# A change to a kernel

A Trainium2 kernel in raw Bass. Each change is traced through the code before it is run; then its result is given, and at the end why.

## The inputs

The reference program's inputs, by name, type and shape:

~~~text
x: float32 [8, 1024, 512]
condB_zX: float32 [8]
condB_zY: float32 [8]
condB_zR: float32 [8]
itok_B_0_2: int32 [8]
itok_B_0_7: int32 [8]
itok_B_0_6: int32 [8]
L1_cond_W1: float32 [512, 128]
L1_cond_b1: float32 [128]
L1_cond_v: float32 [128]
L2_cond_weight: float32 [8, 512, 512]
L2_cond_bias: float32 [8, 512]
L3_cond_down_w: float32 [8, 512, 128]
L3_cond_down_b: float32 [8, 128]
L3_cond_up_w: float32 [8, 128, 512]
L3_cond_up_b: float32 [8, 512]
L3_cond_ln_g: float32 [8, 512]
L3_cond_ln_b: float32 [8, 512]
~~~

## The kernel

This version passes the check below. Parts that the changes do not touch are left out, as marked.

~~~python
from contextlib import ExitStack
import numpy as np
import concourse.bass as bass
from concourse import mybir
F32 = mybir.dt.float32
F32R = mybir.dt.float32r
I32 = mybir.dt.int32
ALU = mybir.AluOpType
ACT = mybir.ActivationFunctionType
AX = mybir.AxisListType
P = 128
BIG = -1.0e30
EPS = 1e-5
TABLE = 4
Z_X, Z_Y, CENTRE, MINUS_R = range(TABLE)
def wait_past(eng, sem, count):
    if isinstance(count, int) and count <= 0:
        return
    eng.wait_ge(sem, count)
class Chain:
    def __init__(self, sem, per_batch):
        self.sem, self.per_batch, self.n = sem, per_batch, 0
# ... lines 23 to 30 left out
def build(nc, x, condB_zX, condB_zY, condB_zR, itok_B_0_2, itok_B_0_7, itok_B_0_6,
          L1_W1, L1_b1, L1_v, L2_w, L2_b, L3_dw, L3_db, L3_uw, L3_ub, L3_g, L3_b, out):
    B, S, D = x.shape
    A = L1_W1.shape[1]
    NJ = S // P
    KD = D // P
    NC = NJ // 2
# ... lines 38 to 42 left out
    YB, XB, OB = 3, 2, 4
    EDGE = 32
    with ExitStack() as ctx:
# ... lines 46 to 49 left out
        def sem(name):
            return ctx.enter_context(nc.semaphore(name))
        ident = sb("ident", [P, P])
# ... lines 53 to 57 left out
        raw3 = sb("raw3", [P, 3, B])
        iota_i = sb("iota_i", [P, NJ], I32)
        table = sb("table", [P, TABLE, B])
        xn = sb("xn", [P, NC, 2, D + 2])
        xu = sb("xu", [P, NC, 2, D])
        xd = sb("xd", [P, 2, 2, D])
# ... lines 64 to 80 left out
        wn_wd = sb("wn_wd", [P, KD + 1, D])
        wn = wn_wd[:, 0:KD, :]
        wd = wn_wd[:, KD, :].rearrange("p (k a) -> p k a", a=P)
        w_diagonal = wn_wd[:, :, :].rearrange("p k h -> p (k h)").rearrange("p (k h) -> p k h", h=D + P)[:, :, 0:P]
        wth = sb("wth", [P, KD, D], F32R)
        wtl = sb("wtl", [P, KD, D], F32R)
        vh = sb("vh", [P, KD, P], F32R)
        vl = sb("vl", [P, KD, P], F32R)
        wu = sb("wu", [P, D])
        wuh = sb("wuh", [P, 2, D], F32R)
        wul = sb("wul", [P, 2, D], F32R)
# ... lines 92 to 94 left out
        g_row = sb("g_row", [P, 2, D])
        start_row = sb("start_row", [P, 2, D])
        rest_row = sb("rest_row", [P, 2, D])
        up_row = sb("up_row", [P, D])
        zf = x2f[:, 0, :]
        zh = sb("zh", [P, S], F32R)
        zl = sb("zl", [P, S], F32R)
        x3 = sb("x3", [P, XB, D])
        o_sb = sb("o_sb", [P, OB, D])
# ... lines 104 to 108 left out
        ends = zh[0:2 * EDGE, :].rearrange("p (j m) -> p j m", m=P)
        edge_parts = zl[0:2 * EDGE, 0:D]
# ... lines 111 to 117 left out
        ys = [ps(f"y{i}", D) for i in range(YB)]
        NF = 5
        front_ps = ctx.enter_context(nc.psum_tensor("front_ps", [P, NF, 512], F32))
        pair_a = front_ps[:, 0:2, :].rearrange("p b n -> p (b n)")
        pair_b = front_ps[:, 2:4, :].rearrange("p b n -> p (b n)")
        cbank = front_ps[:, 4, :]
        hidden_ps = (cbank, pair_a[:, 0:512])
        scalars = pair_a[:, 0:3 * B]
# ... lines 126 to 131 stand in the diff
        GROUP_BANK = ((0, 1, 2), (3, 4, 2))
        GROUP_ORDER = (2, 0, 1)
        NG = len(GROUPS)
        off = [0]
        def cols(n):
            off[0] += n
            return small[:, off[0] - n:off[0]]
# ... lines 139 to 153 left out
        rows_taken = sem("rows_taken")
        const_made = sem("const_made")
        table_made = sem("table_made")
# ... lines 157 to 161 left out
        rows_seeded = sem("rows_seeded")
        sides_added = sem("sides_added")
        squared = sem("squared")
        rows_filled = sem("rows_filled")
# ... lines 166 to 183 left out
        x1t_ready = sem("x1t_ready")
# ... lines 185 to 203 left out
        x2h_ready = sem("x2h_ready")
        x2l_ready = sem("x2l_ready")
        wn_ready = sem("wn_ready")
        v_ps = sem("v_ps")
        vh_ready = sem("vh_ready")
        vl_ready = sem("vl_ready")
        bz_ps = sem("bz_ps")
# ... lines 211 to 216 stand in the diff
        g_loaded = [sem(f"g_loaded{q}") for q in range(2)]
        z_ps = sem("z_ps")
        zf_ready = sem("zf_ready")
        zl_ready = sem("zl_ready")
        y_ps = sem("y_ps")
        y_seeded = sem("y_seeded")
        x3_ready = sem("x3_ready")
# ... lines 224 to 233 left out
        dve_setup = sem("dve_setup")
        pool_own = sem("pool_own")
        x_loaded = [sem(f"x_loaded{c}") for c in range(NC)]
        above_loaded = [sem(f"above_loaded{c}") for c in range(NC)]
        below_added = [sem(f"below_added{c}") for c in range(NC)]
        base_stored = [sem(f"base_stored{i}") for i in range(XB)]
        stored = [sem(f"stored{i}") for i in range(OB)]
        LAST, FIRST_LAST = B - 1, 2
        CONST_DMAS, SCALAR_DMAS, EDGE_DMAS, CONST_MADE = 3, 3, 4, 3
        ABOVE_DMAS = [4] + [1] * (NC - 1)
        BELOW_DMAS = [1] * (NC - 1) + [4]
        def bank(b, t):
            return ys[(NJ * b + t) % YB]
        def half(h):
            return slice(h * HALF, (h + 1) * HALF)
        def blk(j):
            return slice(j * P, (j + 1) * P)
        def run(opening, first, steady, last):
            opening()
            first()
            for b in range(B - 2):
                steady(b, b + 1, b + 2, 1 - b % 2)
            steady(B - 2, B - 1, None, 1)
# ... lines 257 to 261 left out
        def _(sp):
            def col(a):
                return a.rearrange("(p o) -> p o", o=1)
            def load_first(c):
                r0 = c * 2 * P
                sp.dma_start(xn[:, c, :, 1:D + 1], x[0:1, r0:r0 + 2 * P, :].rearrange(
                    "b (j p) d -> p (b j) d", p=P)).then_inc(x_loaded[c], 16)
            def load_constants():
                sp.dma_start(w1[:, :, :], L1_W1.rearrange("(k p) a -> p k a", p=P)).then_inc(const_in, 16)
                sp.dma_start(b1_col[:, :], col(L1_b1)).then_inc(const_in, 16)
                sp.dma_start(v_col[:, :], col(L1_v)).then_inc(const_in, 16)
            def load_above(n, c):
                r0, size = c * 2 * P, 2 * P
                if n > 1:
                    sp.wait_ge(l0_done, NC * (n - 1) + c + 1)
                def get(dst, lo, hi):
# ... lines 278 to 282 left out
                    sp.dma_start(dst, src).then_inc(above_loaded[c], 16)
# ... lines 284 to 290 left out
            def load_own(n, c):
                r0 = c * 2 * P
                sp.wait_ge(l0_done, NC * (n - 1) + c + 1)
                sp.dma_start(xn[:, c, :, 1:D + 1], x[bass.ds(n, 1), r0:r0 + 2 * P, :].rearrange(
                    "b (j p) d -> p (b j) d", p=P)).then_inc(x_loaded[c], 16)
            def token(tok, n, count):
                return sp.value_load(tok.rearrange("(o b) -> o b", o=1)[:, bass.ds(n, 1)],
                                     min_val=0, max_val=count - 1)
# ... lines 299 to 304 stand in the diff
                    sp.dma_start(dst, a[bass.ds(token_value, 1), :].to_broadcast([P, D])).then_inc(row_loaded, 16)
                wait_past(sp, start_ready, n)
                wait_past(sp, rest_ready, n)
                fetch(up_row[:, :], L3_ub, profile)
                wait_past(sp, y_seeded, NJ * (n - 1))
                fetch(start_row[:, n % 2, :], L2_b, subject)
                wait_past(sp, x3_ready, NJ * (n - 1))
                fetch(rest_row[:, n % 2, :], L3_b, profile)
                wait_past(sp, wul_ready, n)
                sp.dma_start(wu[:, :], L3_uw[bass.ds(profile, 1), :, :].rearrange("s p h -> p (s h)")
# ... lines 315 to 321 stand in the diff
                sp.dma_start(wd, L3_dw[bass.ds(profile, 1), :, :].rearrange(
                    "s (k p) h -> p (s k) h", p=P)).then_inc(wt_loaded, 16)
                sp.dma_start(b_col[:, :], L2_b[bass.ds(subject, 1), :].rearrange(
                    "s (k p) -> p (s k)", p=P), allow_slow_non_contiguous=True).then_inc(wt_loaded, 16)
                wait_past(sp, bz_ready, n)
                sp.dma_start(bd_col[:, :], L3_db[bass.ds(profile, 1), :].rearrange("s p -> p s")
                             ).then_inc(wt_loaded, 16)
            def load_scale(n):
                profile = tokens[n][1]
                wait_past(sp, y_free, NJ * (n - 1))
                sp.dma_start(g_row[:, n % 2, :], L3_g[bass.ds(profile, 1), :].to_broadcast([P, D])
                             ).then_inc(g_loaded[n % 2], 16)
            def load_mask(n):
                kind = tokens[n][2]
                sp.wait_ge(const_made, 2)
                wait_past(sp, al_ready, n)
                sp.dma_start(mask[:, :], masks[:, bass.ds(kind, 1), :].rearrange("p o m -> p (o m)")
                             ).then_inc(mask_loaded, 16)
            def load_next(m, c):
                if m + 1 < B:
                    load_above(m + 1, c)
                    load_own(m + 1, c)
            def opening():
# ... lines 345 to 351 left out
                load_tokens(0)
# ... lines 353 to 362 left out
                load_tokens(1)
            def first():
                load_rows(1)
                load_scale(1)
                load_next(1, 0)
                load_mask(1)
                load_linear(1)
# ... lines 370 to 376 stand in the diff
                    load_scale(m)
                    load_next(m, 0)
                    load_mask(m)
                    load_linear(m)
# ... lines 381 to 388 stand in the diff
        @block.gpsimd
        def _(pool):
            own = [0]
            def link(ins):
                own[0] += 1
                ins.then_inc(pool_own, 1)
                pool.wait_ge(pool_own, own[0])
            def diagonals():
                link(pool.memset(strip, 0.0))
# ... lines 398 to 400 left out
                for part in range(2):
                    for side in range(2):
                        column = ends_f[:, :, side * (P - 1)]
                        ins = pool.affine_select(
                            out=column, in_=column, compare_op=ALU.not_equal, fill=1.0,
                            base=-EDGE * part - side * NJ, pattern=[[-1, NJ]], channel_multiplier=1)
                        if part + side < 2:
                            link(ins)
                ins.then_inc(ends_made, 1)
                pool.wait_ge(ends_made, 1)
                link(pool.memset(ident[:, :], 0.0))
                pool.affine_select(out=ident[:, :], in_=ident[:, :], compare_op=ALU.not_equal, fill=1.0,
                                   base=0, pattern=[[-1, P]], channel_multiplier=1).then_inc(const_made, 1)
            def constants():
                link(pool.memset(masks[:, :, :], 0.0))
                for kind, (op, sign) in enumerate(((ALU.is_ge, 1), (ALU.is_ge, -1), (ALU.not_equal, 1))):
                    own_block = masks[:, kind, 0:P]
                    link(pool.affine_select(out=own_block, in_=own_block, compare_op=op, fill=BIG,
                                            base=0, pattern=[[-sign, P]], channel_multiplier=sign))
                for kind, (op, sign) in enumerate(((ALU.is_gt, 1), (ALU.is_gt, -1), (ALU.not_equal, 1))):
                    pairs = masks[:, kind, P:P + NB].rearrange("p (a b) -> p a b", b=NJ)
                    link(pool.affine_select(out=pairs, in_=pairs, compare_op=op, fill=BIG, base=0,
                                            pattern=[[sign, NJ], [-sign, NJ]], channel_multiplier=0))
                count = [masks[:, kind, P + NB:MASK] for kind in range(3)]
                link(pool.iota(iota_i[:, :], pattern=[[P, NJ]], base=1, channel_multiplier=1))
                link(pool.tensor_copy(count[0], iota_i[:, :]))
                link(pool.tensor_scalar(count[1], count[0], -1.0, float(S + 1), ALU.mult, ALU.add))
                pool.memset(count[2], float(S - 1)).then_inc(const_made, 1)
                pool.memset(minus_half[:, :], -0.5).then_inc(const_made, 1)
            def add_below(m, c):
# ... lines 431 to 439 left out
                if c == NC - 1:
# ... lines 441 to 446 left out
            def left_and_right(m, c):
                pool.wait_ge(halo, NC * m + c + 1)
                wait_past(pool, l0_done, NC * m + c - 1)
                pool.tensor_tensor(xd[:, c % 2, :, :], xn[:, c, :, 0:D], xn[:, c, :, 2:D + 2],
# ... lines 451 to 455 left out
            def rest_difference(n):
                pool.wait_ge(row_loaded, 48 * n + 48)
                row = rest_row[:, n % 2, :]
                pool.tensor_tensor(row, row, up_row[:, :], ALU.subtract).then_inc(rest_ready, 1)
# ... lines 460 to 464 left out
            def finish(b, t):
                pool.wait_ge(scaled, NJ * b + t + 1)
                pool.wait_ge(base_stored[t % XB], 16 * (NJ // XB * b + t // XB) + 32)
                pool.dma_start(out[bass.ds(b, 1), blk(t), :].rearrange("b p d -> p (b d)"),
                               o_sb[:, t % OB, :], accum_op=ALU.add).then_inc(stored[t % OB], 16)
            def rest_up(n, q):
                pool.wait_ge(wuh_ready, n + 1)
                pool.tensor_tensor(wul[:, q, :], wu[:, :], wuh[:, q, :].bitcast(F32),
                                   ALU.subtract).then_inc(wul_ready, 1)
            def rest_x2(n, q, k):
                pool.wait_ge(x2h_ready, KD * n + k + 1)
                pool.wait_ge(x2s, NG * (KD * n + k + 1))
                pool.tensor_tensor(x2l[q][:, k, :], x2f[:, k % 2, :], x2h[q][:, k, :].bitcast(F32),
                                   ALU.subtract).then_inc(x2l_ready, 1)
# ... lines 479 to 553 left out
        def _(pe):
            mm = pe.matmul
            def split_product(dst, parts, first, last):
                for q, (lhs, rhs) in enumerate(parts):
                    ins = mm(dst, lhs, rhs, start=first and q == 0, stop=last and q == len(parts) - 1,
                             skip_group_check=True)
                return ins
            def transpose_x1(n, q, c):
# ... lines 562 to 569 stand in the diff
                        ins = pe.transpose(pair[:, k * 2 * P + j * P:k * 2 * P + (j + 1) * P],
                                           x1[q][:, k, 2 * c + j, :], ident[:, :])
                ins.then_inc(xt_ps, 1)
            def fill(bank):
                pe.wait_ge(edges_clear, 1)
                mm(bank, filler[:, 0:P], filler, start=True, stop=True).then_inc(rows_filled, 1)
            def keep_warm():
                pe.wait_ge(edges_clear, 1)
                mm(pair_b[:, 0:512], filler[:, 0:P], filler, start=True, stop=True)
            def spread_scalars():
                pe.wait_ge(scalars_in, 16 * SCALAR_DMAS)
# ... lines 581 to 591 stand in the diff
                mm(row_ps[t], ends[:, t, :], edge_parts, start=False, stop=True, skip_group_check=True
                   ).then_inc(rows_summed, 1)
            def score_hidden(n, q, h):
                pe.wait_ge(x1t_ready, NC * n + 2 * h + 2)
                if n == 0:
                    pe.wait_ge(const_in, 16 * CONST_DMAS)
# ... lines 598 to 604 stand in the diff
                ins.then_inc(h_ps, 1)
            def spread_scores(n, h):
                pe.wait_ge(th_ready, 2 * n + h + 1)
                pe.wait_ge(x1t_ready, NC * n + 3)
                mm(pair_b[:, half(h)], v_col[:, 0:1].to_broadcast([P, P]), th[:, half(h)], start=True, stop=True
                   ).then_inc(sc_ps, 1)
            def scores_by_row(n):
                pe.wait_ge(th_ready, 2 * n + 2)
                for j in range(NJ):
                    ins = mm(SN[:, j:j + 1], th[:, blk(j)], v_col[:, :], start=True, stop=True)
                ins.then_inc(sn_ps, 1)
            def down_through_w(n):
                pe.wait_ge(wn_ready, n + 1)
                pe.wait_ge(th_ready, 2 * n + 2)
                for hb in range(KD):
                    for ob in range(KD):
                        ins = mm(pair_a[:, blk(hb)], wn[:, ob, blk(hb)], wd[:, ob, :],
                                 start=ob == 0, stop=ob == KD - 1)
                ins.then_inc(v_ps, 1)
                for ob in range(KD):
                    ins = mm(BZ, wd[:, ob, :], b_col[:, ob:ob + 1], start=ob == 0, stop=ob == KD - 1)
                ins.then_inc(bz_ps, 1)
            def block_sums(n):
# ... lines 628 to 630 left out
                mm(ZG, ones[:, :], E_ROW, start=True, stop=True).then_inc(g_ps, 1)
            def transpose_w(n, part):
                if part == 0:
                    pe.wait_ge(x2s, KD * NG * (n + 1))
                for hb in W_PARTS[part]:
                    if hb == 3:
                        pe.wait_ge(zf_ready, 4 * n + 4)
                    for ob in range(KD):
                        ins = pe.transpose(w_ps[part][:, (hb - W_PARTS[part][0]) * D + ob * P:
# ... lines 640 to 645 stand in the diff
                pe.wait_ge(bz_ready, n + 1)
                for j in range(4 * h, 4 * h + 4):
                    ins = pe.transpose(pair_a[:, blk(j)], pn[:, blk(j)], ident[:, :])
                ins.then_inc(pt_ps, 1)
            def transpose_alpha(n):
                pe.wait_ge(al_ready, n + 1)
                pe.wait_ge(sb_read, 2 * n + 2)
                for j in range(NJ):
                    ins = pe.transpose(pair_b[:, blk(j)], AL[:, j:j + 1].to_broadcast([P, P]), ident[:, :])
                ins.then_inc(al_ps, 1)
            def pool_blocks(n, q, k, groups):
                for g in groups:
# ... lines 658 to 667 left out
                    for j in range(j0, j1):
                        o = (j - j0) * (P + 1)
                        ins = mm(front_ps[:, GROUP_BANK[k % 2][g], o:o + P + 1], x1[q][:, k, j, :],
# ... lines 671 to 679 left out
                            pe.wait_ge(x2l_ready, KD * n + k + 1)
                        ins = split_product(pair_a[:, half(h)], (
                            (vh[:, k, :], x2h[q][:, k, half(h)]), (vl[:, k, :], x2h[q][:, k, half(h)]),
                            (vh[:, k, :], x2l[q][:, k, half(h)])), k == 0, k == KD - 1)
                    if k == KD - 1:
                        ins.then_inc(z_ps, 1)
            def linear(b, q, t):
# ... lines 687 to 694 stand in the diff
                ins.then_inc(y_ps, 1)
            def adapter_up(b, q, t):
                y = bank(b, t)
                pe.wait_ge(x3_ready, NJ * b + t + 1)
                if t == 0:
                    pe.wait_ge(wul_ready, b + 1)
                if t % (NJ // 2) == 0:
                    pe.wait_ge(zl_ready, 2 * b + t // (NJ // 2) + 1)
                ins = split_product(y[:, :], (
                    (zh[:, blk(t)], wuh[:, q, :]), (zh[:, blk(t)], wul[:, q, :]),
                    (zl[:, blk(t)], wuh[:, q, :])), False, True)
                ins.then_inc(u_ps, 1)
            def opening():
                keep_warm()
                fill(ys[0][:, :])
                spread_scalars()
                keep_warm()
# ... lines 712 to 727 stand in the diff
                score_hidden(0, 0, 1)
# ... lines 729 to 736 stand in the diff
                transpose_alpha(0)
                pool_blocks(0, 0, 0, (1,))
                pool_blocks(0, 0, 0, (0,))
# ... lines 740 to 753 stand in the diff
                linear(0, 0, 1)
                adapter_up(0, 0, 0)
                transpose_x1(1, 1, 2)
                transpose_x1(1, 1, 3)
                score_hidden(1, 1, 0)
                score_hidden(1, 1, 1)
                spread_scores(1, 0)
# ... lines 761 to 831 left out
        def _(act):
            def copy(dst, src):
                return act.activation(dst, src, ACT.Identity)
            def reflect(m, c):
                act.wait_ge(x_loaded[c], 16 * m + 16)
                copy(xn[:, c, :, 0:D + 2:D + 1], xn[:, c, :, 2:D:D - 3]).then_inc(halo, 1)
# ... lines 838 to 850 left out
            def scale_edges():
                act.wait_ge(table_made, 1)
                act.wait_ge(edges_in, 16 * EDGE_DMAS)
                zy = table[0:EDGE, Z_Y, 0:1]
                act.activation(edges_y, edges, ACT.Identity, scale=zy).then_inc(edges_scaled, 1)
                act.activation(edge_parts[0:EDGE, :], edges, ACT.Identity, scale=zy).then_inc(edges_split, 1)
            def square(c):
                act.wait_ge(x_loaded[c], 16)
# ... lines 859 to 864 stand in the diff
                for j in range(2):
                    act.activation(row_ps[2 * c + j], xd[:, c % 2, j, :], ACT.Identity,
                                   scale=scalar(Z_X, 0)).then_inc(rows_seeded, 1)
            def centre(m, c):
                act.wait_ge(around, NC * (m - 1) + c + 1)
                act.activation(xd[:, c % 2, :, :], xn[:, c, :, 1:D + 1], ACT.Identity,
                               bias=scalar(CENTRE, m), scale=scalar(MINUS_R, m)
                               ).then_inc(c_done, 1)
            def keep_x1t(n, q, c):
                act.wait_ge(xt_ps, NC * n + c + 1)
                wait_past(act, y_ps, NJ * (n - 2) + 2 * c + 2)
                pair = (pair_b, pair_a)[c % 2]
                copy(x1t[q][:, :, c * 2 * P:(c + 1) * 2 * P],
                     pair[:, :].rearrange("p (k q) -> p k q", k=KD)).then_inc(x1t_ready, 1)
# ... lines 879 to 887 left out
            def row_exps(n):
                act.wait_ge(negm_ready, n + 1)
                for j in range(NJ):
                    ins = act.activation(pn[:, blk(j)], pn[:, blk(j)], ACT.Exp, bias=NEGM[:, j:j + 1],
                                         accum_out=ZD[:, j:j + 1])
                ins.then_inc(p_exp, 1)
            def round_v(n):
                act.wait_ge(v_ps, n + 1)
                wait_past(act, z_ps, 2 * n)
                copy(vh[:, :, :], pair_a[:, 0:KD * P].rearrange("p (k q) -> p k q", k=KD)
# ... lines 898 to 907 stand in the diff
                copy(wuh[:, q, :], wu[:, :]).then_inc(wuh_ready, 1)
            def keep_p(n, h):
                act.wait_ge(pt_ps, 2 * n + h + 1)
                if h == 0:
                    copy(pt[:, :, P], E_ROW)
                copy(pt[:, 4 * h:4 * h + 4, 0:P], pair_a[:, half(h)].rearrange("p (j l) -> p j l", l=P)
                     ).then_inc(pt_ready, 1)
            def keep_alpha(n):
                act.wait_ge(al_ps, n + 1)
                wait_past(act, x2s, KD * NG * n)
                copy(alb[:, :], pair_b[:, :]).then_inc(alb_ready, 1)
            def round_x2(n, q, k):
                act.wait_ge(x2s, NG * (KD * n + k + 1))
                copy(x2h[q][:, k, :], x2f[:, k % 2, :]).then_inc(x2h_ready, 1)
            def adapter_relu(n, h):
                act.wait_ge(bz_ready, n + 1)
                act.wait_ge(z_ps, 2 * n + h + 1)
                wait_past(act, u_ps, NJ * n - NJ // 2 + h * (NJ // 2))
                act.activation(zf[:, half(h)], pair_a[:, half(h)], ACT.Relu,
                               bias=bz[:, 0:1]).then_inc(zf_ready, 1)
                act.activation(zh[:, half(h)], pair_a[:, half(h)], ACT.Relu,
                               bias=bz[:, 0:1]).then_inc(zf_ready, 1)
# ... lines 930 to 936 stand in the diff
            def scale(b, t):
                o = o_sb[:, t % OB, :]
                act.wait_ge(rstd_ready, NJ * b + t + 1)
                act.wait_ge(y_free, NJ * b + t + 1)
                act.activation(o, o, ACT.Identity, scale=rstd[:, t % OB:t % OB + 1]).then_inc(scaled, 1)
            def store_base(b, t):
                act.wait_ge(x3_ready, NJ * b + t + 1)
                act.dma_start(out[bass.ds(b, 1), blk(t), :].rearrange("b p d -> p (b d)"),
                              x3[:, t % XB, :]).then_inc(base_stored[t % XB], 16)
            def store_last(t):
                act.wait_ge(last_sum, t - FIRST_LAST + 1)
                act.dma_start(out[LAST:LAST + 1, blk(t), :].rearrange("b p d -> p (b d)"),
                              o_sb[:, t % OB, :]).then_inc(last_stored[t % OB], 16)
            def opening():
                load_scalars()
# ... lines 952 to 960 stand in the diff
                seed_rows(1)
                square(2)
                seed_rows(2)
                keep_x1t(0, 0, 0)
                square(3)
                seed_rows(3)
                keep_x1t(0, 0, 1)
                keep_x1t(0, 0, 2)
# ... lines 969 to 974 stand in the diff
                reflect(1, 0)
# ... lines 976 to 987 stand in the diff
                seed(0, 0)
                round_x2(0, 0, 1)
                round_x2(0, 0, 2)
                round_x2(0, 0, 3)
                round_up(1, 1)
                centre(1, 1)
# ... lines 994 to 1003 stand in the diff
                seed(0, 1)
                keep_x1t(1, 1, 1)
                keep_x1t(1, 1, 2)
                keep_x1t(1, 1, 3)
                seed(0, 2)
                seed(0, 3)
# ... lines 1010 to 1014 left out
            def steady(b, n, m, q):
# ... lines 1016 to 1033 left out
                if m is not None:
                    centre(m, 0)
# ... lines 1036 to 1052 left out
                round_w(n, 0)
                if m is not None:
                    centre(m, 1)
# ... lines 1056 to 1061 left out
                round_w(n, 1)
                round_w(n, 2)
# ... lines 1064 to 1066 left out
                if m is not None:
                    centre(m, 2)
# ... lines 1069 to 1071 left out
                if m is not None:
                    centre(m, 3)
# ... lines 1074 to 1099 left out
            for q in range(OB):
                direct = len([t for t in range(FIRST_LAST, NJ) if t % OB == q])
                act.wait_ge(stored[q], 16 * (B * NJ // OB - direct) + 16)
                act.wait_ge(last_stored[q], 16 * direct)
        @block.vector
        def _(dve):
            front = Chain(dve_front, 13)
# ... lines 1107 to 1118 stand in the diff
                dve.memset(ends_f, 0.0).then_inc(edges_clear, 1)
# ... lines 1120 to 1125 stand in the diff
                link(dve.tensor_scalar(table[:, MINUS_R, :], zr, -1.0, None, ALU.mult))
                centre = table[:, CENTRE, :]
                link(dve.tensor_scalar(centre, zx, -2.0, 1.0, ALU.mult, ALU.add))
                link(dve.scalar_tensor_tensor(out=centre, in0=zy, scalar=-2.0, in1=centre,
                                              op0=ALU.mult, op1=ALU.add))
                dve.tensor_tensor(centre, centre, zr, ALU.add).then_inc(table_made, 1)
                dve.wait_ge(table_made, 1)
            def make_sides():
                dve.wait_ge(beside_made, 1)
                dve.tensor_scalar(beside, beside, scalar(Z_Y, 0), None, ALU.mult).then_inc(beside_made, 1)
                dve.wait_ge(beside_made, 2)
                dve.scalar_tensor_tensor(out=sides, in0=strip[:, 1:P + 1], scalar=scalar(CENTRE, 0),
                                         in1=beside, op0=ALU.mult, op1=ALU.add).then_inc(sides_made, 1)
            def make_ends():
                dve.wait_ge(ends_made, 1)
                dve.tensor_copy(ends, ends_f).then_inc(ends_ready, 1)
            def split_edges():
                dve.wait_ge(edges_scaled, 1)
                dve.wait_ge(edges_split, 1)
                dve.tensor_tensor(edge_parts[EDGE:2 * EDGE, :], edges_y, edge_parts[0:EDGE, :].bitcast(F32),
                                  ALU.subtract).then_inc(edges_split, 1)
            def add_sides(c):
                dve.wait_ge(halo, c + 1)
                wait_past(dve, rows_seeded, 2 * c - 2)
                dve.tensor_tensor(xd[:, c % 2, :, :], xn[:, c, :, 0:D], xn[:, c, :, 2:D + 2],
                                  ALU.add).then_inc(sides_added, 1)
            def add_around(m, c):
                dve.wait_ge(scaled_rows, NC * (m - 1) + c + 1)
                dve.wait_ge(pool_a, NC * (m - 1) + c + 1)
# ... lines 1155 to 1157 left out
            def first_diffuse(q, c):
                dve.wait_ge(squared, c + 1)
                for j in range(2):
                    dve.wait_ge(rows_summed, 2 * c + j + 1)
                    ins = dve.scalar_tensor_tensor(
# ... lines 1163 to 1165 left out
                    ins.then_inc(rows_taken, 1)
                dve.wait_ge(rows_taken, 2 * c + 2)
                dve.sem_inc(l0_done, 1)
            def times_x(m, c):
                dve.wait_ge(c_done, NC * (m - 1) + c + 1)
                dve.tensor_tensor(xd[:, c % 2, :, :], xd[:, c % 2, :, :], xn[:, c, :, 1:D + 1],
                                  ALU.mult).then_inc(own_done, 1)
            def diffuse(m, q, c):
                dve.wait_ge(own_done, NC * (m - 1) + c + 1)
# ... lines 1175 to 1179 left out
            def add_identity(n):
# ... lines 1181 to 1183 left out
                ident_all = ident[:, :].rearrange("p (o h) -> p o h", o=1).to_broadcast([P, KD, P])
                dve.tensor_tensor(w_diagonal, w_diagonal, ident_all, ALU.add).then_inc(wn_ready, 1)
# ... lines 1186 to 1197 left out
            def maxima(n):
# ... lines 1199 to 1207 left out
                front.mark(dve.tensor_tensor(ARG[:, 0:NJ], SN, MI, ALU.subtract))
# ... lines 1209 to 1211 left out
                front.mark(dve.tensor_tensor(by_j(ARG[:, NJ:NJ + NB]), by_j(KM), mcar_all, ALU.subtract))
# ... lines 1213 to 1215 left out
                dve.tensor_tensor(ARG[:, NJ + NB:], MCAR, M, ALU.subtract).then_inc(arg_ready, 1)
            def rest_v(n):
                dve.wait_ge(vh_ready, n + 1)
                dve.tensor_tensor(vl[:, :, :], pair_a[:, 0:KD * P].rearrange("p (k q) -> p k q", k=KD),
                                  vh[:, :, :].bitcast(F32), ALU.subtract).then_inc(vl_ready, 1)
# ... lines 1221 to 1240 left out
            def probabilities(n, h):
                for j in range(4 * h, 4 * h + 4):
                    ins = dve.scalar_tensor_tensor(out=pn[:, blk(j)], in0=pn[:, blk(j)],
                                                   scalar=RZ[:, j:j + 1], in1=ident[:, :],
                                                   op0=ALU.mult, op1=ALU.add)
                ins.then_inc(pn_ready, 1)
            def adapter_bias(n):
                dve.wait_ge(bz_ps, n + 1)
                wait_past(dve, zf_ready, 4 * n)
# ... lines 1250 to 1258 stand in the diff
                    sums = front_ps[:, GROUP_BANK[k % 2][g], 0:(j1 - j0) * (P + 1)].rearrange(
                        "p (o i c) -> p o i c", o=1, c=P + 1)[:, :, :, P]
                    ins = dve.tensor_tensor(prod[:, k % 2, :, j0:j1], sums.to_broadcast([P, NJ, j1 - j0]),
                                            by_j(KAP)[:, :, j0:j1], ALU.mult)
                ins.then_inc(products_made, 1)
            def carry(k):
                return CC[:, (k + 1) * NJ:(k + 2) * NJ]
# ... lines 1266 to 1268 left out
            def add_carry(n, k, g):
# ... lines 1270 to 1277 left out
                for j in range(j0, j1):
                    o = (j - j0) * (P + 1)
                    ins = dve.scalar_tensor_tensor(
                        out=x2f[:, k % 2, blk(j)], in0=alb[:, blk(j)], scalar=carry(k)[:, j:j + 1],
                        in1=front_ps[:, GROUP_BANK[k % 2][g], o:o + P], op0=ALU.mult, op1=ALU.add)
                ins.then_inc(x2s, 1)
            def rest_z(n, h):
                dve.wait_ge(zf_ready, 4 * n + 2 * h + 2)
                dve.tensor_tensor(zl[:, half(h)], zf[:, half(h)], zh[:, half(h)].bitcast(F32),
                                  ALU.subtract).then_inc(zl_ready, 1)
# ... lines 1288 to 1302 left out
            def subtract_mean(b, q, t):
                dve.wait_ge(g_loaded[b % 2], 16 * (b // 2) + 16)
                dve.scalar_tensor_tensor(out=o_sb[:, t % OB, :], in0=bank(b, t)[:, :],
                                         scalar=mv[:, t % OB, 0:1], in1=g_row[:, q, :],
                                         op0=ALU.subtract, op1=ALU.mult).then_inc(y_free, 1)
# ... lines 1308 to 1314 left out
                dve.tensor_tensor(x3[:, t % XB, :], bank(b, t)[:, :], rest_row[:, b % 2, :],
                                  ALU.add).then_inc(x3_ready, 1)
            def sum_last(t):
                dve.wait_ge(rstd_ready, NJ * LAST + t + 1)
                dve.wait_ge(x3_ready, NJ * LAST + t + 1)
                dve.wait_ge(y_free, NJ * LAST + t + 1)
                o = o_sb[:, t % OB, :]
# ... lines 1322 to 1330 stand in the diff
                add_sides(2)
                first_diffuse(0, 1)
                add_sides(3)
                first_diffuse(0, 2)
                first_diffuse(0, 3)
                add_identity(0)
                mask_scores(0, 0)
# ... lines 1338 to 1347 stand in the diff
                add_around(1, 1)
                times_x(1, 0)
                diffuse(1, 1, 0)
                carry_products(0, 0)
                carry_sums(0, 0)
                add_carry(0, 0, 2)
                add_carry(0, 0, 0)
                add_carry(0, 0, 1)
                carry_products(0, 1)
                carry_sums(0, 1)
                add_carry(0, 1, 2)
                add_carry(0, 1, 0)
# ... lines 1360 to 1364 left out
                add_carry(0, 2, 1)
                carry_products(0, 3)
                carry_sums(0, 3)
                add_carry(0, 3, 2)
                add_carry(0, 3, 0)
                add_carry(0, 3, 1)
# ... lines 1371 to 1380 stand in the diff
                keep_x3(0, 0)
                diffuse(1, 1, 2)
                diffuse(1, 1, 3)
                rest_z(0, 1)
                moments(0, 0)
                subtract_mean(0, 0, 0)
# ... lines 1387 to 1390 left out
            def steady(b, n, m, q):
# ... lines 1392 to 1440 left out
                rest_w(n, 0)
# ... lines 1442 to 1451 left out
                rest_w(n, 1)
                rest_w(n, 2)
# ... lines 1454 to 1473 left out
            def last():
# ... lines 1475 to 1493 left out
                sum_last(5)
                subtract_mean(LAST, 1, 6)
                keep_x3(LAST, 7)
                sum_last(6)
                moments(LAST, 7)
                subtract_mean(LAST, 1, 7)
# ... lines 1500 to 1506 stand in the diff
        "L3_cond_down_b", "L3_cond_up_w", "L3_cond_up_b", "L3_cond_ln_g", "L3_cond_ln_b"]
def kernel(**inputs):
    import concourse.bacc as bacc
    from concourse.bass_utils import run_bass_kernel_spmd
    nc = bacc.Bacc("TRN2", target_bir_lowering=False, num_devices=1)
    arrays, args = {}, []
# ... lines 1513 to 1520 left out
~~~

## The check

Each version is built for the chip and then run in the instruction-level simulator with its race detector on. The run must end, and the outputs must be finite and agree with the reference within bounds. A version can fail by a data race, a semaphore race, a deadlock, NaN or inf, wrong values, a read of memory that it has not written, or a refusal by the build. The simulator fills memory that was never written with NaN and refuses most reads of bytes that still belong to an earlier tile.

## Change 1, to the kernel above

~~~diff
--- before.py
+++ after.py
@@ -126,6 +126,9 @@
         row_ps = [ys[0][:, :], ys[1][:, :], ys[2][:, :], cbank] * 2
         W_PARTS = ((0, 1), (2,), (3,))
         w_ps = (pair_b, cbank, pair_a[:, 0:D])
+        w0_ps = (ys[0], ys[1], ys[2], ys[0])
+        def w_parts(n):
+            return 3 * n + (1 if n else 0)
         SN, ZG = cbank[:, 0:NJ], cbank[:, NJ:2 * NJ]
         BZ = pair_a[:, 512:513]
         GROUPS = ((0, 3), (3, 6), (6, 8))
@@ -211,6 +214,7 @@
         bz_ready = sem("bz_ready")
         wt_ps = sem("wt_ps")
         wth_ready = sem("wth_ready")
+        banks_cleared = sem("banks_cleared")
         wtl_ready = sem("wtl_ready")
         wuh_ready = sem("wuh_ready")
         wul_ready = sem("wul_ready")
@@ -299,6 +303,9 @@
             tokens = {}
             def load_tokens(n):
                 tokens[n] = (token(itok_B_0_7, n, NSUB), token(itok_B_0_6, n, NPROF), token(itok_B_0_2, n, 3))
+            def load_next_tokens(n):
+                if n < B:
+                    load_tokens(n)
             def load_rows(n):
                 subject, profile, _ = tokens[n]
                 def fetch(dst, a, token_value):
@@ -315,7 +322,7 @@
                              ).then_inc(up_loaded, 16)
             def load_linear(n):
                 subject, profile, _ = tokens[n]
-                wait_past(sp, wt_ps, 3 * n)
+                wait_past(sp, wt_ps, w_parts(n))
                 wait_past(sp, bz_ps, n)
                 sp.dma_start(wn, L2_w[bass.ds(subject, 1), :, :].rearrange(
                     "s (k p) h -> p (s k) h", p=P)).then_inc(wt_loaded, 16)
@@ -370,7 +377,7 @@
                 load_next(1, 1)
                 load_next(1, 2)
                 load_next(1, 3)
-                load_tokens(2)
+                load_next_tokens(2)
             def steady(b, n, m, q):
                 if m is not None:
                     load_rows(m)
@@ -381,8 +388,7 @@
                     load_next(m, 1)
                     load_next(m, 2)
                     load_next(m, 3)
-                    if m + 1 < B:
-                        load_tokens(m + 1)
+                    load_next_tokens(m + 1)
             def last():
                 pass
             run(opening, first, steady, last)
@@ -562,8 +568,10 @@
                 if n == 0:
                     pe.wait_ge(const_made, 1)
                 pe.wait_ge(l0_done, NC * n + c + 1)
-                wait_past(pe, *((wtl_ready, 3 * n - 2), (wtl_ready, 3 * n), (x1t_ready, NC * n + 1),
+                wait_past(pe, *((wtl_ready, w_parts(n) - 2), (wtl_ready, w_parts(n)), (x1t_ready, NC * n + 1),
                                 (x1t_ready, NC * n + 2))[c])
+                if n == 1 and c == 1:
+                    pe.wait_ge(zf_ready, 4)
                 pair = (pair_b, pair_a)[c % 2]
                 for k in range(KD):
                     for j in range(2):
@@ -581,11 +589,12 @@
                 pe.wait_ge(ones_made, 1)
                 mm(scalars, ones[0:1, :], raw3[0:1, :, :].rearrange("p q b -> p (q b)"), start=True, stop=True
                    ).then_inc(scalars_ps, 1)
-            def sum_rows(t):
+            def sum_sides(t):
                 pe.wait_ge(rows_seeded, t + 1)
                 if t == 0:
                     pe.wait_ge(sides_made, 1)
                 mm(row_ps[t], sides, xn[:, t // 2, t % 2, 1:D + 1], start=False, stop=False, skip_group_check=True)
+            def sum_ends(t):
                 if t == 0:
                     pe.wait_ge(ends_ready, 1)
                     pe.wait_ge(edges_split, 2)
@@ -598,7 +607,7 @@
                     pe.wait_ge(rows_taken, NJ)
                 if h == 0:
                     wait_past(pe, x2s, KD * NG * n)
-                    wait_past(pe, wtl_ready, 3 * n - 1)
+                    wait_past(pe, wtl_ready, w_parts(n) - 1)
                 for k in range(KD):
                     ins = mm(hidden_ps[h], w1[:, k, :], x1t[q][:, k, half(h)],
                              start=k == 0, stop=k == KD - 1)
@@ -640,6 +649,19 @@
                                                       (hb - W_PARTS[part][0]) * D + (ob + 1) * P],
                                            wn[:, ob, blk(hb)], ident[:, :])
                 ins.then_inc(wt_ps, 1)
+            def transpose_first_w(hb):
+                pe.wait_ge(wn_ready, 1)
+                pe.wait_ge(rows_taken, NJ)
+                if hb == 3:
+                    pe.wait_ge(wtl_ready, 1)
+                for ob in range(KD):
+                    ins = pe.transpose(w0_ps[hb][:, blk(ob)], wn[:, ob, blk(hb)], ident[:, :])
+                ins.then_inc(wt_ps, 1)
+            def clear_banks():
+                pe.wait_ge(wtl_ready, 4)
+                for t in range(YB):
+                    ins = mm(ys[t][:, :], ends[0:1, 3, :], zh[0:1, 0:D], start=True, stop=True)
+                ins.then_inc(banks_cleared, 1)
             def transpose_p(n, h):
                 pe.wait_ge(pn_ready, 2 * n + h + 1)
                 pe.wait_ge(vl_ready, n + 1)
@@ -687,8 +709,8 @@
                 y = bank(b, t)
                 pe.wait_ge(y_seeded, NJ * b + t + 1)
                 for k in range(KD):
-                    if t == 0 and k != 1:
-                        pe.wait_ge(wtl_ready, 3 * b + (1, 1, 2, 3)[k])
+                    if t == 0 and (k != 1 or b == 0):
+                        pe.wait_ge(wtl_ready, w_parts(b) + ((1, 1, 2, 3) if b else (1, 2, 3, 4))[k])
                     ins = split_product(y[:, :], (
                         (x2h[q][:, k, blk(t)], wth[:, k, :]), (x2h[q][:, k, blk(t)], wtl[:, k, :]),
                         (x2l[q][:, k, blk(t)], wth[:, k, :])), False, k == KD - 1)
@@ -712,16 +734,24 @@
                 fill(ys[1][:, :])
                 fill(ys[2][:, :])
                 fill(cbank)
-                sum_rows(0)
-                sum_rows(1)
-                sum_rows(2)
-                sum_rows(3)
+                sum_sides(0)
+                sum_sides(1)
+                sum_ends(0)
+                sum_sides(2)
+                sum_ends(1)
+                sum_sides(3)
+                sum_ends(2)
+                sum_ends(3)
                 transpose_x1(0, 0, 0)
-                sum_rows(4)
-                sum_rows(5)
+                sum_sides(4)
+                sum_ends(4)
+                sum_sides(5)
+                sum_ends(5)
                 transpose_x1(0, 0, 1)
-                sum_rows(6)
-                sum_rows(7)
+                sum_sides(6)
+                sum_ends(6)
+                sum_sides(7)
+                sum_ends(7)
                 transpose_x1(0, 0, 2)
                 transpose_x1(0, 0, 3)
                 score_hidden(0, 0, 0)
@@ -729,8 +759,12 @@
                 spread_scores(0, 0)
                 spread_scores(0, 1)
                 scores_by_row(0)
+                transpose_first_w(0)
+                transpose_first_w(1)
+                transpose_first_w(2)
                 down_through_w(0)
                 block_sums(0)
+                transpose_first_w(3)
                 transpose_p(0, 0)
             def first():
                 transpose_p(0, 1)
@@ -740,14 +774,12 @@
                 pool_blocks(0, 0, 0, (2,))
                 pool_blocks(0, 0, 1, (0, 1))
                 pool_blocks(0, 0, 1, (2,))
+                clear_banks()
                 pool_blocks(0, 0, 2, (0, 1))
                 pool_blocks(0, 0, 2, (2,))
                 pool_blocks(0, 0, 3, (0, 1))
                 pool_blocks(0, 0, 3, (2,))
                 adapter_down(0, 0)
-                transpose_w(0, 0)
-                transpose_w(0, 1)
-                transpose_w(0, 2)
                 transpose_x1(1, 1, 0)
                 linear(0, 0, 0)
                 transpose_x1(1, 1, 1)
@@ -859,6 +891,7 @@
                 wait_past(act, l0_done, c - 1)
                 act.activation(square0[:, c % 2, :, :], xn[:, c, :, 1:D + 1], ACT.Square).then_inc(squared, 1)
             def seed_rows(c):
+                act.wait_ge(table_made, 1)
                 act.wait_ge(sides_added, c + 1)
                 act.wait_ge(rows_filled, min(2 * c + 2, 4))
                 wait_past(act, l0_done, c - 1)
@@ -898,10 +931,13 @@
                      ).then_inc(vh_ready, 1)
             def round_w(n, part):
                 lo, hi = W_PARTS[part][0], W_PARTS[part][-1] + 1
-                act.wait_ge(wt_ps, 3 * n + part + 1)
+                act.wait_ge(wt_ps, w_parts(n) + part + 1)
                 wait_past(act, y_ps, NJ * n)
                 copy(wth[:, lo:hi, :], w_ps[part].rearrange("p (k q) -> p k q", k=hi - lo)
                      ).then_inc(wth_ready, 1)
+            def round_first_w(hb):
+                act.wait_ge(wt_ps, hb + 1)
+                copy(wth[:, hb, :], w0_ps[hb][:, :]).then_inc(wth_ready, 1)
             def round_up(n, q):
                 act.wait_ge(up_loaded, 16 * n + 16)
                 wait_past(act, y_free, NJ * (n - 1))
@@ -930,7 +966,7 @@
             def seed(b, t):
                 act.wait_ge(start_ready, b + 1)
                 if NJ * b + t < YB:
-                    act.wait_ge(rows_taken, NJ)
+                    act.wait_ge(banks_cleared, 1)
                 else:
                     act.wait_ge(y_free, NJ * b + t - YB + 1)
                 copy(bank(b, t)[:, :], start_row[:, b % 2, :]).then_inc(y_seeded, 1)
@@ -952,9 +988,9 @@
                 load_edges()
                 reflect(0, 0)
                 square(0)
-                scale_edges()
                 reflect(0, 1)
                 seed_rows(0)
+                scale_edges()
                 reflect(0, 2)
                 square(1)
                 reflect(0, 3)
@@ -969,6 +1005,9 @@
                 keep_x1t(0, 0, 3)
                 hidden(0, 0)
                 hidden(0, 1)
+                round_first_w(0)
+                round_first_w(1)
+                round_first_w(2)
                 round_up(0, 0)
             def first():
                 small_exps(0)
@@ -976,12 +1015,13 @@
                 reflect(1, 1)
                 row_exps(0)
                 round_v(0)
+                round_first_w(3)
                 reflect(1, 2)
                 scale_rows(1, 0)
                 scale_rows(1, 1)
-                centre(1, 0)
                 keep_p(0, 0)
                 keep_p(0, 1)
+                centre(1, 0)
                 reflect(1, 3)
                 keep_alpha(0)
                 round_x2(0, 0, 0)
@@ -994,10 +1034,7 @@
                 scale_rows(1, 2)
                 scale_rows(1, 3)
                 adapter_relu(0, 0)
-                round_w(0, 0)
                 adapter_relu(0, 1)
-                round_w(0, 1)
-                round_w(0, 2)
                 centre(1, 2)
                 keep_x1t(1, 1, 0)
                 centre(1, 3)
@@ -1107,12 +1144,7 @@
             back = Chain(dve_back, NJ)
             def by_j(a):
                 return a.rearrange("p (a b) -> p a b", b=NJ)
-            def make_table():
-                made = [0]
-                def link(ins):
-                    made[0] += 1
-                    ins.then_inc(dve_setup, 1)
-                    dve.wait_ge(dve_setup, made[0])
+            def clear_tiles():
                 dve.memset(filler, 0.0).then_inc(edges_clear, 1)
                 dve.memset(edges, 0.0).then_inc(edges_clear, 1)
                 dve.memset(ones[:, :], 1.0).then_inc(ones_made, 1)
@@ -1120,6 +1152,12 @@
                 dve.wait_ge(strip_made, 1)
                 dve.tensor_tensor(beside, strip[:, 0:P], strip[:, 2:P + 2],
                                   ALU.add).then_inc(beside_made, 1)
+            def write_table():
+                made = [0]
+                def link(ins):
+                    made[0] += 1
+                    ins.then_inc(dve_setup, 1)
+                    dve.wait_ge(dve_setup, made[0])
                 dve.wait_ge(scalars_ps, 1)
                 zx, zy, zr = (scalars[:, q * B:(q + 1) * B] for q in range(3))
                 link(dve.tensor_copy(table[:, Z_X:Z_Y + 1, :], scalars[:, 0:2 * B].rearrange("p (q b) -> p q b", b=B)))
@@ -1250,9 +1288,13 @@
                 dve.tensor_tensor(bz[:, :], BZ, bd_col[:, :], ALU.add).then_inc(bz_ready, 1)
             def rest_w(n, part):
                 lo, hi = W_PARTS[part][0], W_PARTS[part][-1] + 1
-                dve.wait_ge(wth_ready, 3 * n + part + 1)
+                dve.wait_ge(wth_ready, w_parts(n) + part + 1)
                 dve.tensor_tensor(wtl[:, lo:hi, :], w_ps[part].rearrange("p (k q) -> p k q", k=hi - lo),
                                   wth[:, lo:hi, :].bitcast(F32), ALU.subtract).then_inc(wtl_ready, 1)
+            def rest_first_w(hb):
+                dve.wait_ge(wth_ready, hb + 1)
+                dve.tensor_tensor(wtl[:, hb, :], w0_ps[hb][:, :], wth[:, hb, :].bitcast(F32),
+                                  ALU.subtract).then_inc(wtl_ready, 1)
             def carry_products(n, k):
                 dve.wait_ge(p_mm, KD * n + k + 1)
                 for g, (j0, j1) in enumerate(GROUPS):
@@ -1322,9 +1364,10 @@
                 dve.scalar_tensor_tensor(out=o, in0=o, scalar=rstd[:, t % OB:t % OB + 1], in1=x3[:, t % XB, :],
                                          op0=ALU.mult, op1=ALU.add).then_inc(last_sum, 1)
             def opening():
+                add_sides(0)
+                write_table()
+                make_sides()
                 make_ends()
-                add_sides(0)
-                make_sides()
                 split_edges()
                 add_sides(1)
                 first_diffuse(0, 0)
@@ -1338,10 +1381,14 @@
                 mask_scores(0, 1)
             def first():
                 maxima(0)
+                rest_first_w(0)
+                rest_first_w(1)
                 adapter_bias(0)
                 block_weights(0)
                 row_weights(0)
                 rest_v(0)
+                rest_first_w(2)
+                rest_first_w(3)
                 probabilities(0, 0)
                 probabilities(0, 1)
                 add_around(1, 0)
@@ -1371,10 +1418,7 @@
                 times_x(1, 1)
                 add_around(1, 2)
                 diffuse(1, 1, 1)
-                rest_w(0, 0)
-                rest_w(0, 1)
                 add_around(1, 3)
-                rest_w(0, 2)
                 times_x(1, 2)
                 rest_z(0, 0)
                 times_x(1, 3)
@@ -1500,7 +1544,7 @@
                 sum_last(7)
             for slot in range(XB):
                 dve.sem_inc(base_stored[slot], 16)
-            make_table()
+            clear_tiles()
             run(opening, first, steady, last)
 _INS = ["x", "condB_zX", "condB_zY", "condB_zR", "itok_B_0_2", "itok_B_0_7", "itok_B_0_6",
         "L1_cond_W1", "L1_cond_b1", "L1_cond_v", "L2_cond_weight", "L2_cond_bias", "L3_cond_down_w",
~~~

### Trace

1. The hunks, in order.
- New names `w0_ps = (ys[0], ys[1], ys[2], ys[0])`, `w_parts(n)` = 0, 4, 7, 10, and the semaphore `banks_cleared`.
- SP: `load_next_tokens` guards the token loads; `load_linear` waits `wt_ps` at `w_parts(n)`.
- `transpose_x1`: new `wtl_ready` counts, and `zf_ready` 4 for n=1, c=1.
- `sum_rows` becomes `sum_sides` plus `sum_ends`.
- `score_hidden`: count `w_parts(n) - 1`.
- PE adds `transpose_first_w` (ys banks) and `clear_banks` (ys, reading `ends` and `zh`).
- `linear`: new counts. PE opening and first: rows interleaved, W moved early, three `transpose_w(0, ...)` removed.
- ACT: `seed_rows` waits `table_made`; `round_w` recounted; `round_first_w` added; `seed` waits `banks_cleared`; `scale_edges` and `centre(1, 0)` moved.
- DVE: `make_table` split in two; `rest_w` recounted; `rest_first_w` added; `add_sides(0)`, `write_table`, `make_sides`, `make_ends` reordered.

2. Counts. Batch 0 gives `wt_ps`, `wth_ready` and `wtl_ready` four increments each, later batches three. For n=1, `round_w(1, 0)` waits `wt_ps` 5, the first part of batch 1. For n=2, `transpose_x1` c=0 waits `wtl_ready` 5 (pair_b part), c=1 waits 7 (all parts), and `score_hidden` waits 6 (the cbank part). `linear(1, ...)` waits 5, 5, 6, 7, and `linear(0, ...)` at t=0 waits 1, 2, 3, 4. The last batch follows the same rule, so the numbers agree.

3. Does the opening still turn over? DVE runs `clear_tiles` first, so `fill` and `ones` are served. `add_sides(0)` needs halo 1, from ACT's `reflect(0, 0)`. `write_table` needs `scalars_ps`, behind PE's keep_warm and fill, which need only `edges_clear`. ACT `seed_rows(0)` needs `table_made`, `sides_added` 1 and `rows_filled` 2; PE's second fill follows `spread_scalars`. No link returns to ACT beyond the earlier `load_scalars` and `reflect(0, 0)`.

4. Does the table have a writer before each read? `seed_rows` formerly ran behind `scale_edges`, which waited on the table. That order is gone, but `act.wait_ge(table_made, 1)` takes its place. `make_sides` is covered on DVE by the closing `dve.wait_ge(table_made, 1)` of `write_table`. `link` now lives in `write_table`, and `clear_tiles` uses no link.

5. Rows. PE runs sides 0, 1, ends 0, sides 2. Sides 2 needs `rows_seeded` 3, from `seed_rows(1)`, which needs `sides_added` 2. DVE runs `add_sides(1)` before `first_diffuse(0, 0)`, so DVE is not yet waiting on `rows_summed` when it must supply that. Before it, `split_edges` needs `scale_edges`, which ACT reaches right after `seed_rows(0)`. Ends increment `rows_summed` in the order 0 to 7. Could row 4 overwrite ys[0] too soon? `seed_rows(2)` waits `l0_done` 1, after rows 0 and 1 are taken; `seed_rows(3)` waits 2. Two open sums lie in different banks, so neither disturbs the other's bits.

6. First-W transposes. They wait `wn_ready` 1 and `rows_taken` 8, so DVE has finished reading all ys banks. `round_first_w` waits `wt_ps` hb+1, and `rest_first_w` waits `wth_ready` hb+1, so ACT and DVE never read one bank at once. hb=3 reuses ys[0] behind `wtl_ready` 1, which comes after both readers of hb=0. `rest_first_w` reads one PSUM and one SBUF tensor, which is legal on VectorE.

7. Is there a cycle around hb=3? PE waits `wtl_ready` 1 from DVE's `rest_first_w(0)`, after `maxima(0)`, whose scores PE issued earlier. ACT did `round_first_w(0)` before `small_exps`, so `block_sums` can be fed next. DVE's `rest_first_w(3)` needs ACT's `round_first_w(3)` after `round_v`; `v_ps` is signalled before `block_sums`. DVE has passed `row_weights` and `rest_v` by then, so ACT's `row_exps` was served. No cycle appears.

8. has_written bits. The Trainium skill's PSUM page says a `first_mm` write clears the whole bank's bits in its quadrants, and VectorE/ScalarE writes do not set them. Four separate transposes could therefore leave columns with clear bits, and `linear` starts with `False` on an ACT seed. Does the seed survive? `clear_banks` writes all 512 columns of all three banks with `start=True`, setting every bit over 128 partitions; the seed then overwrites the data. `seed` waits `banks_cleared` 1 for the first three tiles.

9. Operands of `clear_banks`: `ends[0:1, 3, :]` is [1, 128], `zh[0:1, 0:D]` is [1, D], both F32R. `make_ends` wrote row 0 of zh, and PE waited `ends_ready` in `sum_ends(0)`. The next zh writer is `adapter_relu(0, 0)`, waiting `z_ps` 1, signalled later on PE. By the tensor-engine page matmuls complete in program order, so that covers the read. `wtl_ready` 4 covers every ys reader.

10. Does `seed(0, 0)` block ACT? It sits before `round_x2(0, 0, 1)`. PE reaches `clear_banks` after k=1 pooling, whose bank 2 reuse needs only the k=0 `add_carry` on DVE. Those depend on `keep_alpha`, already issued. k=2 pooling comes after the clear.

11. Removed waits. `transpose_w(0, 0)` carried `x2s` 12 ahead of the pair_b rewrite. Is pair_b free at `transpose_x1(1, 1, 0)`? `adapter_down(0, 0)` runs just before it and shows `pe.wait_ge(x2l_ready, KD * n + k + 1)`, i.e. 4 at k=3; Pool's `rest_x2` for k=3 waits `x2s` 12. That covers the readers. The `zf_ready` 4 wait carried by part 2 for pair_a is restored explicitly at n=1, c=1; later n keep it through `wtl_ready` 7 and beyond. cbank for `score_hidden(1, ...)` is held by `x2s` 12.

12. `load_linear(1)` now may run earlier. It waits `wt_ps` 4 and `bz_ps` 1: both users of wn, and wd and b_col, are done on PE. bd_col still waits `bz_ready`. Its `wt_loaded` increments follow all batch 0 work gated by `wn_ready`.

13. `centre(1, 0)` after `keep_p`: DVE's `times_x(1, 0)` waits `c_done` 1, but both `probabilities` calls precede it, so PE can finish `transpose_p(0, 1)` and ACT moves on. The later `centre(1, 3)` behind `keep_x1t(1, 1, 0)` needs `l0_done` 5, from the early `diffuse(1, 1, 0)`.

14. The setup views (`square0`, `ends_f`, `filler`, `edges_y`) are defined in left-out lines. The earlier writes to wth and wtl come after `rows_taken` 8, when those visible uses are over. Whether `ends_f` shares bytes with xd, now written before `make_ends`, is not shown.

15. No fault was reached. The riskiest new access is reusing the ys banks for W ahead of the seeds; `pe.wait_ge(wtl_ready, 4)` and `act.wait_ge(banks_cleared, 1)` close it. The forecast is a pass, with the unseen aliases as the residue.

Verdict before the run: it passes the check (chance of passing: 83 in 100).

### Result

The version passed the check.

## Why change 1 passed

A near version failed with a data race:

~~~text
RaceCondition: Single-core race (core 0)
READ(table) without proper synchronization with prior op WRITE(table) which is DVE instruction #7, but this READ is only synchronized with DVE instructions through #6.
Prior Instruction I-5688 : DVE TensorCopy wait:S[scalars_ps]>=1 out=[dt.float32@table_set:[[32, 128], [1, 16]]] in=[dt.float32@front_ps_set:[[2560, 128], [1, 16]]]  update:S[dve_setup]++1
Current Instruction I-4423 : ACT Activation wait:S[rows_filled]>=2 out=[dt.float32@y0_set:[[512, 128], [1, 512]]] in=[dt.float32@xd_set:[[2048, 128], [1, 512]], 0, dt.float32@table_set:[[32, 128], [1, 1]], 0] func=ActivationFunctionType.Identity  update:S[rows_seeded]++1
~~~

From that version to this one (the hunks that bear on the fault; 8 others are left out):

~~~diff
--- before.py
+++ after.py
@@ -883,4 +892,5 @@
                 act.activation(square0[:, c % 2, :, :], xn[:, c, :, 1:D + 1], ACT.Square).then_inc(squared, 1)
             def seed_rows(c):
+                act.wait_ge(table_made, 1)
                 act.wait_ge(sides_added, c + 1)
                 act.wait_ge(rows_filled, min(2 * c + 2, 4))
~~~

The moved order could break most easily at ACT's first read of the table. `write_table()` now runs after `add_sides(0)`, and `seed_rows(0)` runs before `scale_edges()`. In the earlier kernel two things protected the read `scale=scalar(Z_X, 0)`. `scale_edges` waited on `table_made` earlier on ACT, and `make_table()`, with its closing `dve.wait_ge(table_made, 1)`, ran on DVE before any `add_sides`. Both are gone.

What remains is `act.wait_ge(sides_added, c + 1)`, which orders ACT only behind `add_sides(0)`. On DVE the five instructions of `clear_tiles` come first, `add_sides(0)` is the sixth and the `tensor_copy` into `table` the seventh. The message says exactly this: the write is "DVE instruction #7", I-5688, and the read, I-4423 into y0, is synchronized "through #6".

The passing version adds `act.wait_ge(table_made, 1)` to `seed_rows`. `table_made` is incremented by the last table write, after the linked chain, so every table column is ordered. The rule comes from the message and the code: a cross-engine read needs a wait that covers the write itself, not an earlier instruction on the same queue.

The 8 other hunks between the two versions are not printed, and this message does not test them; no run that leaves them out singly is shown.

On a chip. No chip run of this version is shown, and a pass in the simulator leaves that open.

The trace in hindsight. The forecast was right, and step 4 decided it: it names the lost order through `scale_edges` and the `table_made` wait that replaces it. Step 15 ranks the ys banks as riskiest; the near run stopped at the table.

False in step 2: "`linear(1, ...)` waits 5, 5, 6, 7". The condition `k != 1 or b == 0` skips k=1, so the waits are 5, 6, 7 at k = 0, 2, 3.

Steps 7, 10 and 13 rest partly on left-out lines (`block_sums`, `pool_blocks`, `diffuse`); only step 14 marks its own. The pass settles, for the checker, the doubts on `ends_f` aliasing and on cycles.

To carry over. When a compute instruction's setup write is moved later on its engine's queue, or a reader of it is moved ahead of the instruction that carried the wait, check that each reader on another engine waits on a semaphore raised by that write, by a later compute instruction of its engine, or by something behind a wait or an explicit drain that covers the write.
